# A change to a kernel

A Trainium2 kernel in raw Bass. Each change is traced through the code before it is run; then its result is given, and at the end why.

## The inputs

From the reference program:

~~~python
kernel_name = 'mk_xattn_ffn_d4_seqx_r8_7c3b1a'
~~~

The reference program's inputs, by name, type and shape:

~~~text
x: float32 [64, 64, 128]
ctx_1024: float32 [64, 64, 128]
itok_BxS2_0_2047: int32 [64, 64]
mask_Bx16xSxS2_ff0: float32 [64, 16, 64, 64]
mask_1x1xSxS2_ik1: int32 [1, 1, 64, 64]
L0_xattn_W_q: float32 [128, 256]
L0_xattn_W_k: float32 [128, 256]
L0_xattn_W_v: float32 [128, 128]
L0_xattn_W_o: float32 [128, 128]
L0_xattn_lambda_q1: float32 [16, 8]
L0_xattn_lambda_k1: float32 [16, 8]
L0_xattn_lambda_q2: float32 [16, 8]
L0_xattn_lambda_k2: float32 [16, 8]
L0_xattn_rms_scale: float32 [8]
L0_ffn_ln1_g: float32 [128]
L0_ffn_ln1_b: float32 [128]
L0_ffn_w1: float32 [512, 128]
L0_ffn_b1: float32 [512]
L0_ffn_ln2_g: float32 [512]
L0_ffn_ln2_b: float32 [512]
L0_ffn_w2: float32 [128, 512]
L0_ffn_b2: float32 [128]
L1_xattn_wq: float32 [128, 128]
L1_xattn_bq: float32 [128]
L1_xattn_wk: float32 [128, 128]
L1_xattn_bk: float32 [128]
L1_xattn_wv: float32 [128, 128]
L1_xattn_bv: float32 [128]
L1_xattn_wo: float32 [128, 128]
L1_xattn_bo: float32 [128]
L1_ffn_w_router: float32 [128, 8]
L1_ffn_w_up: float32 [7, 128, 512]
L1_ffn_w_gate: float32 [7, 128, 512]
L1_ffn_w_down: float32 [7, 512, 128]
L1_ffn_ws_up: float32 [128, 512]
L1_ffn_ws_gate: float32 [128, 512]
L1_ffn_ws_down: float32 [512, 128]
L2_xattn_Wq_w: float32 [128, 128]
L2_xattn_Wq_b: float32 [128]
L2_xattn_Wk_w: float32 [128, 128]
L2_xattn_Wk_b: float32 [128]
L2_xattn_Wv_w: float32 [128, 128]
L2_xattn_Wv_b: float32 [128]
L2_xattn_Wo_w: float32 [128, 128]
L2_xattn_Wo_b: float32 [128]
L2_ffn_Wr: float32 [128, 64]
L2_ffn_br: float32 [64]
L2_ffn_Wup: float32 [64, 128, 32]
L2_ffn_bup: float32 [64, 32]
L2_ffn_Wgate: float32 [64, 128, 32]
L2_ffn_bgate: float32 [64, 32]
L2_ffn_Wdown: float32 [64, 32, 128]
L2_ffn_bdown: float32 [64, 128]
L3_xattn_Wq: float32 [128, 128]
L3_xattn_bq: float32 [128]
L3_xattn_Wk: float32 [128, 128]
L3_xattn_bk: float32 [128]
L3_xattn_Wv: float32 [128, 128]
L3_xattn_bv: float32 [128]
L3_xattn_Wo: float32 [128, 128]
L3_xattn_bo: float32 [128]
L3_ffn_gate_w: float32 [64, 128]
L3_ffn_gate_bias: float32 [64]
L3_ffn_w_gate: float32 [64, 128, 64]
L3_ffn_w_up: float32 [64, 128, 64]
L3_ffn_w_down: float32 [64, 64, 128]
~~~

## The kernel

This version passes the check below. Parts that the changes do not touch are left out, as marked.

~~~python
from contextlib import ExitStack
import concourse.bass as bass
from concourse import mybir
ALU = mybir.AluOpType
ACT = mybir.ActivationFunctionType
AX = mybir.AxisListType
F32 = mybir.dt.float32
BF16 = mybir.dt.bfloat16
I32 = mybir.dt.int32
U32 = mybir.dt.uint32
P = 128
BATCH, SEQ, D = 64, 64, 128
TOK = BATCH * SEQ
NT = TOK // P
HEADS, DH = 16, 8
# ... lines 16 to 18 left out
class Memory:
    def __init__(self, nc, stack):
        self.nc, self.stack, self.part, self.sems = nc, stack, "", []
        sb = self.kept
# ... lines 23 to 25 left out
        self.ident = sb("ident", [P, P], F32)
        self.identb = sb("identb", [P, P], BF16)
# ... lines 28 to 34 left out
    def kept(self, name, shape, dt):
        return self.stack.enter_context(self.nc.sbuf_tensor("kept_" + name, shape, dt))
# ... lines 37 to 50 left out
def wait_past(eng, sem, value):
    if not isinstance(value, int) or value > 0:
        eng.wait_ge(sem, value)
# ... lines 54 to 106 left out
def layer_norm(nc, m, part, to_xT=True, router=None, rows=None, also=None, measured=True):
    m.part = part
    with ExitStack() as own:
# ... lines 110 to 114 left out
        psT = own.enter_context(nc.psum_tensor(part + "psT", [P, 2, 512], F32))
# ... lines 116 to 126 left out
        with nc.Block() as block:
# ... lines 128 to 182 left out
            def _(act):
# ... lines 184 to 187 left out
                def take(g, u, n):
                    act.wait_ge(hatT_ready, g + 1)
                    if router:
                        wait_past(act, hatT_copied, 2 * (g - 1))
                        act.activation(hatT[:, u, :], psT[:, u, :], ACT.Copy).then_inc(hatT_taken, 1)
                        return
                    act.activation(m.xT[:, bass.ds(512 * g, 512)], psT[:, u, :], ACT.Copy).then_inc(hatT_taken, 1)
                peeled(act, groups, take)
            @block.tensor
            def _(pe):
                if not to_xT:
                    return
                def turn(g, u, n):
                    pe.wait_ge(hat_ready, g + 1)
                    wait_past(pe, hatT_taken, g - 1)
                    for j in range(4):
                        last = pe.transpose(psT[:, u, j * D:(j + 1) * D], xh[:, u, j, :], m.ident[:, :])
                    last.then_inc(hatT_ready, 1)
# ... lines 206 to 216 left out
HV = 16
LAMBDA_INIT = 0.8
WIDTH = 64
REGIONS = 8
def attention(nc, m, part, norm, wq, wk, wv, wo=None, bq=None, bk=None, bv=None, bo=None,
# ... lines 222 to 225 left out
    M = NT * CH
    VW = D // CH
    W = VW // (2 * REGIONS // 2)
    LS = 2 if diff else 1
    LP = LS + 1
    with ExitStack() as own:
        def sb(name, shape, dt=F32):
            return own.enter_context(nc.sbuf_tensor(f"{part}_{name}", shape, dt))
        def pb(name, shape, dt=F32):
            return own.enter_context(nc.psum_tensor(f"{part}_{name}", shape, dt))
# ... lines 236 to 240 left out
        RW = 2 * (W + 1)
        WIDE = max(RW, WIDTH)
        VZ = sb("VZ", [P, 2, REGIONS * RW + WIDE - RW])
# ... lines 244 to 247 left out
        On = sb("On", [P, 2 * HV // 2, W])
        if diff:
# ... lines 250 to 252 left out
            Z = sb("Z", [P, 2, 2, 512])
            mx2 = sb("mx2", [P, 2, HV])
        else:
            Wo, OT = sb("Wo", [P, D]), sb("OT", [P, P])
            bqc, bkc, bvc = sb("bq", [P, 1]), sb("bk", [P, 1]), sb("bv", [P, 1])
            bvm, bias = sb("bvm", [P, P]), sb("bias", [P, D])
# ... lines 259 to 262 left out
        def loads(sp):
# ... lines 264 to 266 left out
            if not diff:
                sp.dma_start(Wo[:, :], wo).then_inc(loaded, 16)
                for column, b in ((bqc, bq), (bkc, bk), (bvc, bv)):
                    sp.dma_start(column[:, :], b.rearrange("(p a) -> p a", a=1)).then_inc(loaded, 16)
                sp.dma_start(bias[:, :], bo.partition_broadcast(P)).then_inc(loaded, 16)
# ... lines 272 to 279 left out
        psS = pb("psS", [P, 4, 512])
        psT = pb("psT", [P, 2, 512])
        psP = pb("psP", [P, 512])
        psO = pb("psO", [P, 512])
# ... lines 284 to 286 left out
        chained, prepared = m.sem("chained"), m.sem("prepared")
        staged, carried, qk_done, qk_taken, v_done, v_taken = (m.sem(n) for n in (
            "staged", "carried", "qk_done", "qk_taken", "v_done", "v_taken"))
        scored, s_taken, shifted, exped, turned, pt_ready = (m.sem(n) for n in (
            "scored", "s_taken", "shifted", "exped", "turned", "pt_ready"))
        maxed, summed, inverted, normed, folded, ot_taken = (m.sem(n) for n in (
            "maxed", "summed", "inverted", "normed", "folded", "ot_taken"))
        biased, y_ready, x_added = m.sem("biased"), m.sem("y_ready"), m.sem("x_added")
        dots_ready, lam_exps, mask_in, half_in = m.sem("dots_ready"), m.sem("lam_exps"), *(
# ... lines 296 to 299 left out
        PERIOD = 4
        run = lambda eng, stages: pipelined(eng, M, stages, period=PERIOD)
# ... lines 302 to 304 left out
        with nc.Block() as block:
            @block.sync
            def _(sp):
                if diff:
                    def load_masks(i, s, n):
                        wait_past(sp, s_taken, 2 * (i - 3))
                        c = s % 2
                        for b in range(2):
                            src = add_mask[bass.ds(2 * tile_of(s, n) + b, 1), 8 * c:8 * c + 8, :, :]
                            sp.dma_start(amask[0:SEQ, s, b, :, :], src.rearrange("a h q k -> (a q) h k")).then_inc(half_in[s], 16)
                    def repeat_masks(i, s, n):
                        sp.wait_ge(half_in[s], 32 * n + 32)
                        sp.dma_start(amask[SEQ:P, s, :, :, :], amask[0:SEQ, s, :, :, :]).then_inc(mask_in[s], 16)
                    run(sp, [(2, load_masks), (0, repeat_masks)])
            @block.gpsimd
            def _(pool):
                pool.memset(spare[:, :], 0.0).then_inc(carried, 1)
                pool.wait_ge(carried, 1)
                pool.wait_ge(prepared, 2)
                pool.wait_ge(m.ctx_in, 16)
                def stage_ctx(i, s, n):
# ... lines 326 to 329 left out
                    pool.tensor_copy(cst[:, s % 2, :, :, :], tokens.unsqueeze(2).broadcast_to([P, 2, 2, SEQ])).then_inc(staged, 1)
                    if not diff:
                        mine = m.X[:, bass.ds(i, 1), :].rearrange("p a d -> p (a d)")
                        pool.tensor_tensor(mine, mine, bias[:, :], ALU.add).then_inc(biased, 1)
                def shift_masked(i, s, n):
                    for a in range(2):
                        pool.wait_ge(maxed, 2 * i + a + 1)
                        wait_past(pool, turned, 2 * i - 3 + a)
                        pool.tensor_tensor(E[:, s % 2, a, :].rearrange("p (v k) -> p v k", k=SEQ), Z[:, s % 2, a, :].rearrange("p (v k) -> p v k", k=SEQ),
                                           mx2[:, s % 2, 8 * a:8 * a + 8].unsqueeze(2).broadcast_to([P, 8, SEQ]), ALU.subtract).then_inc(shifted, 1)
                run(pool, [(1, stage_ctx)] + ([(1, shift_masked)] if diff else []))
            @block.tensor
            def _(pe):
                if not diff:
                    pe.wait_ge(prepared, 1)
                    pe.matmul(psO[:, 0:D], bvm[:, :], Wo[:, :], start=True, stop=True).then_inc(dots_ready, 1)
                pe.wait_ge(prepared, 2)
                pe.wait_ge(m.ctx_in, 16)
                def project_qk(i, s, n):
# ... lines 349 to 354 left out
                def project_v(i, s, n):
# ... lines 356 to 364 left out
                def score(i, s, n):
                    pe.wait_ge(qk_taken, i + 1)
                    for a in range(2):
                        wait_past(pe, s_free, 2 * i - 1 + a)
                        for g in (2 * a, 2 * a + 1):
                            rows = slice(32 * g, 32 * g + 32)
                            for b in range(2):
                                last = pe.matmul(psS[:, g, b * P:b * P + P], QM[rows, s % 2, b, :, :].rearrange("p h q -> p (h q)"),
                                                 KM[rows, s % 2, b, :, :].rearrange("p j k -> p (j k)"), start=True, stop=True)
                        last.then_inc(scored, 1)
                def turn(i, s, n):
                    for a in range(2):
                        pe.wait_ge(exped, 2 * i + a + 1)
                        wait_past(pe, pt_ready, 2 * i - 1 + a)
                        for r in range(4):
                            last = pe.transpose(psT[:, a, r * P:r * P + P], E[:, s % 2, a, r * P:r * P + P], m.ident[:, :])
                        last.then_inc(turned, 1)
                def weigh(i, s, n):
# ... lines 383 to 385 left out
                    for r in range(REGIONS):
                        last = pe.matmul(psO[:, r * RW:r * RW + WIDE], PT[:, s % 2, 2 * (r % 4) + r // 4, :],
                                         VZ[:, s % 2, r * RW:r * RW + WIDE], start=True, stop=True)
                    last.then_inc(summed, 1)
                def fold(i, s, n):
                    pe.wait_ge(normed, i + 1)
                    for b in range(2):
                        mine = On[:, 8 * b:8 * b + 8, :].rearrange("p r w -> p (r w)")
                        if diff:
                            last = pe.matmul(psO[64 * b:64 * b + 64, OTP], m.fold[:, :], mine, start=True, stop=True)
                        else:
                            last = pe.matmul(psO[:, SUMS + 64 * b:SUMS + 64 * b + 64], mine, m.fold[:, :], start=True, stop=True)
                    last.then_inc(folded, 1)
                def project_out(i, s, n):
                    pe.wait_ge(ot_taken, i + 1)
                    pe.matmul(psO[:, 0:D], OT[:, :], Wo[:, :], start=True, stop=True).then_inc(y_ready, 1)
                if diff:
                    run(pe, [(LS, score), (-2, fold), (LP, project_qk), (0, project_v), (0, turn), (-1, weigh)])
                else:
                    run(pe, [(LS, score), (LP, project_qk), (-2, fold), (0, project_v), (-2, project_out), (0, turn), (-1, weigh)])
            @block.scalar
            def _(act):
                if diff:
                    act.wait_ge(dots_ready, 1)
                    act.activation(lamv[:, 0, 0:HEADS], lamv[:, 1, 0:HEADS], ACT.Exp)
                    act.activation(lamv[:, 2, 0:HEADS], lamv[:, 3, 0:HEADS], ACT.Exp).then_inc(lam_exps, 1)
                def take_v(i, s, n):
# ... lines 413 to 416 left out
                    for j in range(2):
                        last = act.activation(regions(s % 2)[:, :, j, 0:W], v[:, :, j, :], ACT.Copy, scale=m.half_mask[:, j:j + 1])
                    last.then_inc(v_taken, 1)
                def exponent(i, s, n):
                    for a in range(2):
                        act.wait_ge(shifted, 2 * i + a + 1)
                        act.activation(E[:, s % 2, a, :], E[:, s % 2, a, :], ACT.Exp,
                                       scale=1.0 if diff else QK_SCALE).then_inc(exped, 1)
                def take_pt(i, s, n):
                    wait_past(act, summed, i - 1)
                    for a in range(2):
                        act.wait_ge(turned, 2 * i + a + 1)
                        act.activation(PT[:, s % 2, 4 * a:4 * a + 4, :].rearrange("p r q -> p (r q)"), psT[:, a, :], ACT.Copy).then_inc(pt_ready, 1)
                def take_o(i, s, n):
                    act.wait_ge(folded, i + 1)
                    if diff:
                        c = s % 2
                        act.activation(Oall[:, bass.ds(tile_of(s, n), 1), VW * c:VW * c + VW].rearrange("p a d -> p (a d)"), psO[:, OTP],
                                       ACT.Copy).then_inc(ot_taken, 1)
                        return
                    wait_past(act, y_ready, i)
                    act.activation(OT[:, :], psO[:, OTP], ACT.Copy).then_inc(ot_taken, 1)
                run(act, [(-2, take_o), (1, exponent), (0, take_pt), (0, take_v)])
            @block.vector
            def _(dve):
                chain = Chain(dve, chained)
                chain.link(dve.memset(VZ[:, :, :], 1.0))
# ... lines 444 to 453 left out
                if diff:
# ... lines 455 to 459 left out
                    last.then_inc(dots_ready, 1)
# ... lines 461 to 467 left out
                    dve.memset(rs[:, :], 0.0).then_inc(prepared, 2)
                else:
                    chain.link(dve.memset(bvm[:, :], 1.0))
                    dve.tensor_scalar(bvm[:, :], bvm[:, :], bvc[:, 0:1], None, ALU.mult).then_inc(prepared, 1)
                    dve.wait_ge(dots_ready, 1)
                    dve.tensor_tensor(bias[:, :], bias[:, :], psO[:, 0:D], ALU.add).then_inc(prepared, 1)
                def take_qk(i, s, n):
# ... lines 475 to 485 left out
                def add_masks(i, s, n):
                    dve.wait_ge(mask_in[s], 16 * n + 16)
                    wait_past(dve, shifted, 2 * (i - 1))
                    for a in range(2):
                        dve.wait_ge(scored, 2 * i + a + 1)
                        by_batch = lambda v: v.rearrange("p g (b w) -> p g b w", b=2)
                        dve.tensor_tensor(by_batch(Z[:, s % 2, a, :].rearrange("p (g w) -> p g w", g=2)), by_batch(psS[:, 2 * a:2 * a + 2, 0:256]),
                                          amask[:, s, :, 4 * a:4 * a + 4, :].rearrange("p b (g j) k -> p g b (j k)", j=2),
                                          ALU.add).then_inc(s_taken, 1)
                    for a in range(2):
                        dve.wait_ge(s_taken, 2 * i + a + 1)
                        dve.tensor_reduce(mx2[:, s % 2, 8 * a:8 * a + 8], Z[:, s % 2, a, :].rearrange("p (v k) -> p v k", k=SEQ),
                                          AX.X, ALU.max).then_inc(maxed, 1)
                def shift(i, s, n):
                    banks = [psS[:, 2 * a:2 * a + 2, 0:256].rearrange("p g (v k) -> p g v k", k=SEQ) for a in range(2)]
                    tops = [mx[:, 8 * a:8 * a + 8].rearrange("p (g v) -> p g v", g=2) for a in range(2)]
                    passes = 4 if keep_mask is not None else 2
                    if keep_mask is not None:
                        m3 = drop[:, :].unsqueeze(1).unsqueeze(1).broadcast_to([P, 2, 4, SEQ])
                        n3 = neg[:, :].unsqueeze(1).unsqueeze(1).broadcast_to([P, 2, 4, SEQ])
                        for a in range(2):
                            dve.wait_ge(scored, 2 * i + a + 1)
                            dve.memset(carrier[:, a:a + 1], 0.0)
                            dve.copy_predicated(banks[a], m3, n3).then_inc(maxed, 1)
                    for a in range(2):
                        if keep_mask is not None:
                            dve.wait_ge(maxed, passes * i + a + 1)
                        else:
                            dve.wait_ge(scored, 2 * i + a + 1)
                            wait_past(dve, shifted, 2 * i)
                        dve.tensor_reduce(tops[a], banks[a], AX.X, ALU.max).then_inc(maxed, 1)
                    for a in range(2):
                        dve.wait_ge(maxed, passes * i + passes - 1 + a)
                        wait_past(dve, turned, 2 * i - 3 + a)
                        last = dve.tensor_tensor(E[:, s % 2, a, :].rearrange("p (g v k) -> p g v k", g=2, k=SEQ), banks[a],
                                                 tops[a].unsqueeze(3).broadcast_to([P, 2, 4, SEQ]), ALU.subtract)
                        last.then_inc(shifted, 1)
                def norm(i, s, n):
# ... lines 524 to 527 left out
                    if diff:
                        dve.tensor_tensor(rs[:, :], rs[:, :], coef[:, s % 2, :, :].rearrange("p b r -> p (b r)"), ALU.mult).then_inc(inverted, 1)
                        dve.wait_ge(inverted, 2 * i + 2)
                        dve.tensor_tensor(On[:, :, :], O_[:, :, 0:W], rs[:, :].unsqueeze(2).broadcast_to([P, HV, W]), ALU.mult).then_inc(normed, 1)
                        return
                    dve.tensor_tensor(inv[:, :, :], rs[:, :].unsqueeze(2).broadcast_to([P, HV, 2]),
                                      m.half_mask[:, :].unsqueeze(1).broadcast_to([P, HV, 2]), ALU.mult).then_inc(inverted, 1)
                    dve.wait_ge(inverted, 2 * i + 2)
                    dve.tensor_tensor(On[:, :, :].rearrange("p r (h d) -> p r h d", d=DH), O_[:, :, 0:W].rearrange("p r (h d) -> p r h d", d=DH),
                                      inv[:, :, :].unsqueeze(3).broadcast_to([P, HV, 2, DH]), ALU.mult).then_inc(normed, 1)
                def residual(i, s, n):
                    dve.wait_ge(y_ready, i + 1)
                    dve.wait_ge(biased, i + 1)
                    dve.tensor_tensor(m.X[:, i, :], m.X[:, i, :], psO[:, 0:D], ALU.add).then_inc(x_added, 1)
                def measure(i, s, n):
                    dve.wait_ge(x_added, i + 1)
                    dve.bn_stats(m.stats[:, i, :], m.X[:, i, :])
                if diff:
                    run(dve, [(-2, norm), (LS, add_masks), (LP, take_qk)])
                else:
                    run(dve, [(-2, norm), (1, shift), (-2, residual), (LP, take_qk), (-3, measure)])
def attention_rows(nc, m, part, norm, wq, wk, wv, wo, bq, bk, bv, bo, keep_mask=None):
    m.part = part
    PAIRS = HEADS // 2
    PW = 2 * (DH + 1)
    OW = PAIRS * PW
    with ExitStack() as own:
        def sb(name, shape, dt=F32):
            return own.enter_context(nc.sbuf_tensor(f"{part}_{name}", shape, dt))
        def pb(name, shape, dt=F32):
            return own.enter_context(nc.psum_tensor(f"{part}_{name}", shape, dt))
        Wq, Wk, Wv, Wo = sb("Wq", [P, D]), sb("Wk", [P, D]), sb("Wv", [P, D]), sb("Wo", [P, D])
        bqc, bkc, bvc = sb("bq", [P, 1]), sb("bk", [P, 1]), sb("bv", [P, 1])
        bvm, bias = sb("bvm", [P, P]), sb("bias", [P, D])
        mask4 = sb("mask4", [P, 4])
        cst = sb("cst", [P, 2, 2, 2, SEQ])
        Q, K = sb("Q", [P, 2, P]), sb("K", [P, 2, P])
        KM = sb("KM", [P, 2, 4, P])
        VZ = sb("VZ", [P, 2 * PAIRS, 2, DH + 1])
        Z = sb("Z", [P, 2, 512])
        ET = sb("ET", [P, PAIRS, P])
        mx, rs = sb("mx", [P, HEADS]), sb("rs", [P, HEADS])
        On, OT = sb("On", [P, HEADS, DH]), sb("OT", [P, P])
# ... lines 571 to 577 stand in the diff
            sp.dma_start(Wq[:, :], wq).then_inc(loaded, 16)
            sp.dma_start(Wk[:, :], wk).then_inc(loaded, 16)
            sp.dma_start(Wv[:, :], wv).then_inc(loaded, 16)
            sp.dma_start(Wo[:, :], wo).then_inc(loaded, 16)
            for column, b in ((bqc, bq), (bkc, bk), (bvc, bv)):
                sp.dma_start(column[:, :], b.rearrange("(p a) -> p a", a=1)).then_inc(loaded, 16)
            sp.dma_start(bias[:, :], bo.partition_broadcast(P)).then_inc(loaded, 16)
            if keep_mask is not None:
                for h in range(2):
                    sp.dma_start(keep[64 * h:64 * h + 64, :], keep_mask[0, 0]).then_inc(loaded, 16)
# ... lines 588 to 598 stand in the diff
        scored, maxed, shifted, turned, exped = (m.sem(n) for n in ("scored", "maxed", "shifted", "turned", "exped"))
        summed, inverted, normed, o_turned, o_taken = (m.sem(n) for n in ("summed", "inverted", "normed", "o_turned", "o_taken"))
        y_ready, x_added = m.sem("y_ready"), m.sem("x_added")
        LOADS = 16 * (8 + (2 if keep_mask is not None else 0))
        run = lambda eng, stages: pipelined(eng, NT, stages)
        at_most = lambda v: min(v, NT) if isinstance(v, int) else v
        with nc.Block() as block:
            @block.gpsimd
            def _(pool):
                pool.memset(spare[:, :], 0.0).then_inc(carried, 1)
                pool.wait_ge(carried, 1)
                pool.wait_ge(prepared, 2)
                pool.wait_ge(m.ctx_in, 16)
                def stage_ctx(i, s, n):
# ... lines 613 to 616 left out
                    pool.tensor_copy(cst[:, s, :, :, :], tokens.unsqueeze(2).broadcast_to([P, 2, 2, SEQ])).then_inc(staged, 1)
                    mine = m.X[:, bass.ds(i, 1), :].rearrange("p a d -> p (a d)")
                    pool.tensor_tensor(mine, mine, bias[:, :], ALU.add).then_inc(biased, 1)
                def part_heads(i, s, n):
                    pool.wait_ge(qk_taken, 2 * i + 2)
                    wait_past(pool, scored, i - 1)
                    pool.tensor_tensor(KM[:, s, :, :], K[:, s, :].unsqueeze(1).broadcast_to([P, 4, P]),
                                       mask4[:, :].unsqueeze(2).broadcast_to([P, 4, P]), ALU.mult).then_inc(km_ready, 1)
                run(pool, [(1, stage_ctx), (1, part_heads)])
# ... lines 626 to 632 stand in the diff
                    wait_past(pe, v_taken, 2 * (i - 1))
                    wait_past(pe, qk_taken, 2 * i)
                    pe.matmul(psP[:, 0:P], Wq[:, :], m.xT[:, bass.ds(P * i, P)], start=True, stop=True)
                    pe.matmul(psP[:, P:2 * P], Wk[:, :], m.ctxT[:, bass.ds(P * i, P)], start=True, stop=True).then_inc(qk_done, 1)
                def project_v(i, s, n):
                    pe.wait_ge(staged, i + 1)
                    pe.wait_ge(qk_taken, 2 * at_most(i + 2))
                    for b in range(2):
                        last = pe.matmul(psP[:, 256 + b * P:256 + b * P + P], cst[:, s, b, :, :].rearrange("p t k -> p (t k)"),
                                         Wv[:, :], start=True, stop=True)
                    last.then_inc(v_done, 1)
                def score(i, s, n):
                    pe.wait_ge(km_ready, i + 1)
# ... lines 646 to 652 stand in the diff
                            chans = slice(32 * g, 32 * g + 32)
                            last = pe.matmul(psS[rows, g, 0:256], Q[chans, s, rows], KM[chans, s, :, rows],
                                             start=keep_mask is None, stop=True)
                    last.then_inc(scored, 1)
# ... lines 657 to 684 stand in the diff
                def take_qk(i, s, n):
                    act.wait_ge(qk_done, i + 1)
                    wait_past(act, scored, i - 1)
                    act.activation(K[:, s, :], psP[:, P:2 * P], ACT.Identity, bias=bkc[:, 0:1]).then_inc(qk_taken, 1)
                    act.activation(Q[:, s, :], psP[:, 0:P], ACT.Identity, bias=bqc[:, 0:1]).then_inc(qk_taken, 1)
                def take_v(i, s, n):
                    act.wait_ge(v_done, i + 1)
                    wait_past(act, summed, i)
                    v = psP[:, 256:512].rearrange("p (r j d) -> p r j d", j=2, d=DH)
                    for j in range(2):
                        act.activation(VZ[:, :, j, 0:DH], v[:, :, j, :], ACT.Copy, scale=m.half_mask[:, j:j + 1]).then_inc(v_taken, 1)
                def exponent(a):
# ... lines 697 to 710 stand in the diff
                chain.link(dve.memset(VZ[:, :, :, :], 0.0))
                for j in range(2):
                    dve.memset(VZ[64 * j:64 * j + 64, :, j, DH:DH + 1], 1.0)
                    dve.tensor_scalar(mask4[:, 2 * j:2 * j + 2], m.head_mask[:, 0:2], m.head_mask[:, 2 + j:3 + j], None, ALU.mult)
                chain.link(dve.memset(bvm[:, :], 1.0))
                dve.wait_ge(loaded, LOADS)
# ... lines 717 to 729 stand in the diff
                    dve.wait_ge(scored, i + 1)
                    wait_past(dve, shifted, 2 * i)
                    dve.tensor_reduce(mx[:, :].rearrange("p (g v) -> p g v", v=4), psS[:, :, 0:256].rearrange("p g (v k) -> p g v k", k=SEQ),
                                      AX.X, ALU.max).then_inc(maxed, 1)
                    if keep_mask is not None:
                        dve.wait_ge(maxed, 2 * i + 1)
                        dve.tensor_scalar(mx[:, :], mx[:, :], floor[:, 0:1], None, ALU.max).then_inc(maxed, 1)
                def shift(a):
                    def half(i, s, n):
                        dve.wait_ge(maxed, STEPS * (i + 1))
                        wait_past(dve, turned, 2 * i - 1 + a)
                        out = Z[:, a, :].rearrange("p (g v k) -> p g v k", g=2, k=SEQ)
                        tops = mx[:, 8 * a:8 * a + 8].rearrange("p (g v) -> p g v", v=4).unsqueeze(3).broadcast_to([P, 2, 4, SEQ])
                        if keep_mask is not None:
                            dve.scalar_tensor_tensor(out, scores(a), floor[:, 0:1], tops, ALU.max, ALU.subtract).then_inc(shifted, 1)
                        else:
                            dve.tensor_tensor(out, scores(a), tops, ALU.subtract).then_inc(shifted, 1)
                    return half
                def weigh_down(i, s, n):
                    dve.wait_ge(summed, i + 1)
                    wait_past(dve, o_turned, i)
                    dve.reciprocal(rs[:, :], O_[:, :, DH]).then_inc(inverted, 1)
                    dve.wait_ge(inverted, i + 1)
                    dve.tensor_tensor(On[:, :, :], O_[:, :, 0:DH], rs[:, :].unsqueeze(2).broadcast_to([P, HEADS, DH]), ALU.mult).then_inc(normed, 1)
                def residual(i, s, n):
# ... lines 755 to 765 stand in the diff
        def sb(name, shape, dt=F32):
            return own.enter_context(nc.sbuf_tensor(f"{part}_{name}", shape, dt))
        Wo, sc = sb("Wo", [P, D]), sb("sc", [P, 1])
        sq, inv = sb("sq", [P, NT * D]), sb("inv", [P, NT * HEADS])
        On, OT = sb("On", [P, 2, HEADS, DH]), sb("OT", [P, 2, P])
        psT = own.enter_context(nc.psum_tensor(part + "_psT", [P, 2, 512], F32))
        psY = own.enter_context(nc.psum_tensor(part + "_psY", [P, 2, 512], F32))
        loaded, chained, ms_ready, rms_ready = m.sem("loaded"), m.sem("chained"), m.sem("ms_ready"), m.sem("rms_ready")
        normed, turned, ot_ready, y_ready, x_added = (m.sem(n) for n in ("normed", "turned", "ot_ready", "y_ready", "x_added"))
        wo_scaled = m.sem("wo_scaled")
        with nc.Block() as block:
            @block.sync
            def _(sp):
                sp.dma_start(Wo[:, :], wo).then_inc(loaded, 16)
                sp.dma_start(sc[:, :], rms_scale).then_inc(loaded, 16)
            @block.vector
            def _(dve):
# ... lines 783 to 788 left out
                dve.tensor_scalar(Wo[:, :], Wo[:, :], sc[:, 0:1], 1.0 - LAMBDA_INIT, ALU.mult, ALU.mult).then_inc(wo_scaled, 1)
                dve.wait_ge(rms_ready, 1)
                chain.link(dve.reciprocal(inv[:, :], sq[:, 0:NT * HEADS]))
                def norm(i, u, n=None):
                    wait_past(dve, turned, i - 1)
                    dve.tensor_tensor(On[:, u, :, :], Oall[:, bass.ds(i, 1), :].rearrange("p a (h w) -> p (a h) w", w=DH),
                                      inv[:, bass.ds(HEADS * i, HEADS)].unsqueeze(2).broadcast_to([P, HEADS, DH]),
                                      ALU.mult).then_inc(normed, 1)
                def measure(i):
                    dve.wait_ge(x_added, i + 1)
                    dve.bn_stats(m.stats[:, i, :], m.X[:, i, :])
                def residual(i, u, n=None):
                    dve.wait_ge(y_ready, i + 1)
                    dve.tensor_tensor(m.X[:, i, :], m.X[:, i, :], psY[:, u, 0:D], ALU.add).then_inc(x_added, 1)
                def step(i, u, n=None):
                    norm(i, u)
                    residual(i - 1, 1 - u)
                    if not isinstance(i, int) or i > 1:
                        measure(i - 2)
# ... lines 808 to 810 left out
                residual(NT - 1, 1)
                measure(NT - 2)
                measure(NT - 1)
            @block.scalar
            def _(act):
                act.wait_ge(ms_ready, 1)
                act.activation(sq[:, 0:NT * HEADS], inv[:, :], ACT.Sqrt).then_inc(rms_ready, 1)
                def take(i, u, n=None):
                    act.wait_ge(turned, i + 1)
                    wait_past(act, y_ready, i - 1)
                    act.activation(OT[:, u, :], psT[:, u, 0:P], ACT.Copy).then_inc(ot_ready, 1)
                peeled(act, NT, take)
            @block.tensor
            def _(pe):
                pe.wait_ge(wo_scaled, 1)
                def turn(i, u, n=None):
                    pe.wait_ge(normed, i + 1)
                    wait_past(pe, ot_ready, i - 1)
                    pe.transpose(psT[:, u, 0:P], On[:, u, :, :].rearrange("p h w -> p (h w)"), m.ident[:, :]).then_inc(turned, 1)
                def project(i, u, n=None):
                    pe.wait_ge(ot_ready, i + 1)
                    wait_past(pe, x_added, i - 1)
                    pe.matmul(psY[:, u, 0:D], OT[:, u, :], Wo[:, :], start=True, stop=True).then_inc(y_ready, 1)
                def step(i, u, n=None):
                    turn(i, u)
                    project(i - 1, 1 - u)
                turn(0, 0)
# ... lines 838 to 849 left out
def bit_ffn(nc, m, t):
    m.part = "bit"
    C = HID0 // P
    G = NT // 4
    with ExitStack() as own:
        def sb(name, shape, dt=F32):
            return own.enter_context(nc.sbuf_tensor(f"bit_{name}", shape, dt))
        def pb(name, shape, dt=F32):
            return own.enter_context(nc.psum_tensor(f"bit_{name}", shape, dt))
# ... lines 859 to 883 left out
        psT = pb("psT", [P, 2, 1024], BF16)
        psH = pb("psH", [P, 4, HID0])
        psY = pb("psY", [P, 2, 512])
# ... lines 887 to 891 left out
        n_ready, hq_ready, hq_turned, hqT_ready, down_ready, x_added = (m.sem(n) for n in (
            "n_ready", "hq_ready", "hq_turned", "hqT_ready", "down_ready", "x_added"))
        affined, rounded, xn_ready, x_affined = m.sem("affined"), m.sem("rounded"), m.sem("xn_ready"), m.sem("x_affined")
        PAIRS = NT // 2
        LOADS = 16 * 8
        with nc.Block() as block:
            @block.vector
            def _(dve):
# ... lines 900 to 911 left out
                chain.link(dve.tensor_scalar(wmean[:, :], psY[:, 0, 0:2], 1.0 / (HID0 * D), EPS, ALU.mult, ALU.max))
# ... lines 913 to 920 left out
                dve.tensor_copy(w1T[:, :], psT[:, 0, 0:HID0])
                dve.tensor_copy(w2T[:, :, :], psT[:, 1, 0:HID0].rearrange("p (c d) -> p c d", c=C)).then_inc(wT_ready, 1)
# ... lines 923 to 947 left out
                def bias(g, u, n):
# ... lines 949 to 953 left out
                def measure(g, u, n):
# ... lines 955 to 957 left out
                pipelined(dve, G, [(1, quantise), (2, normalise_x), (0, bias), (-1, measure)])
# ... lines 959 to 979 left out
                def residual(k, s, n):
                    dve.wait_ge(down_ready, k + 1)
                    wait_past(dve, x_added, 2 * k)
                    for j in range(2):
                        last = dve.scalar_tensor_tensor(y[:, j, :], psY[:, s % 2, j * D:j * D + D], undo2[:, s, j:j + 1], b2[:, :], ALU.mult, ALU.add)
                    last.then_inc(x_added, 1)
                    dve.wait_ge(x_added, 2 * k + 1)
                    tiles = m.X[:, bass.ds(2 * k, 2), :]
                    dve.tensor_tensor(tiles, tiles, y[:, :, :], ALU.add).then_inc(x_added, 1)
                def measure_x(k, s, n):
                    dve.wait_ge(x_added, 2 * k + 2)
# ... lines 991 to 1010 left out
            def _(act):
                act.wait_ge(r_in, 1)
                act.activation(R[:, :], tmp[:, :], ACT.Sqrt).then_inc(r_out, 1)
                def take(g, u, n):
                    act.wait_ge(xq_turned, g + 1)
                    wait_past(act, up_ready, 4 * (g - 1))
                    act.activation(xqT[:, u, :], psT[:, u, 0:4 * D], ACT.Copy).then_inc(xqT_ready, 1)
# ... lines 1018 to 1027 left out
                def normalise(k, s, n):
                    wait_past(act, hq_ready, k - 3)
                    for j in range(2):
                        last = act.activation(hn[:, s, j, :], H[:, bass.ds(2 * k + j, 1), :].rearrange("p a h -> p (a h)"), ACT.Identity,
                                              bias=shift2[:, bass.ds(2 * k + j, 1)], scale=rstd2[:, bass.ds(2 * k + j, 1)])
                    last.then_inc(n_ready, 1)
                def to_integers(k, s, n):
                    act.wait_ge(rounded, k + 1)
                    wait_past(act, hq_turned, k - 1)
                    act.activation(hq[:, s % 2, :], hn[:, s, :, :].rearrange("p j h -> p (j h)"), ACT.Identity, bias=minus[:, 0:1]).then_inc(hq_ready, 1)
                def take_h(k, s, n):
                    act.wait_ge(hq_turned, k + 1)
                    wait_past(act, down_ready, k - 1)
                    act.activation(hqT[:, s % 2, :], psT[:, s % 2, :], ACT.Copy).then_inc(hqT_ready, 1)
                pipelined(act, PAIRS, [(-1, take_h), (2, normalise), (0, to_integers)], period=4)
            @block.tensor
            def _(pe):
                pe.wait_ge(wsum_ready, 1)
                pe.matmul(psY[:, 0, 0:2], ones[:, :], wsum[:, :], start=True, stop=True).then_inc(wtot_ready, 1)
# ... lines 1047 to 1053 left out
                def turn(g, u, n):
                    pe.wait_ge(xq_ready, g + 1)
                    wait_past(pe, xqT_ready, g - 1)
                    for j in range(4):
                        last = pe.transpose(psT[:, u, j * D:j * D + D], xq[:, u, j * D:j * D + D], m.identb[:, :])
                    last.then_inc(xq_turned, 1)
# ... lines 1060 to 1071 left out
                def down(k, s, n):
                    pe.wait_ge(hqT_ready, k + 1)
                    wait_past(pe, x_added, 2 * (k - 1))
# ... lines 1075 to 1082 left out
BLOCKS = (TOK + EXP1 * (P - 1)) // P
def expert_ffn(nc, m, t):
    C, G = HID1 // P, NT // 4
# ... lines 1086 to 1088 left out
    with ExitStack() as own:
        def sb(name, shape, dt=F32):
            return own.enter_context(nc.sbuf_tensor(f"ex_{name}", shape, dt))
        def pb(name, shape, dt=F32):
            return own.enter_context(nc.psum_tensor(f"ex_{name}", shape, dt))
# ... lines 1094 to 1103 left out
        top, total, weight = sb("top", [P, NT]), sb("total", [P, NT]), sb("weight", [P, NT])
# ... lines 1105 to 1109 left out
        S = sb("S", [P, NT, D])
# ... lines 1111 to 1126 left out
        psX, psY = pb("psX", [P, 512]), pb("psY", [P, 512])
        chained, shifted, exped = (m.sem(n) for n in ("chained", "shifted", "exped"))
# ... lines 1129 to 1150 left out
        def shared_take(act, g, half):
            act.wait_ge(down_done, C * g + C)
            act.activation(S[:, bass.ds(4 * g, 4), :].rearrange("p j d -> p (j d)"), psH[:, half, :], ACT.Copy).then_inc(s_written, 1)
# ... lines 1154 to 1159 left out
        with nc.Block() as block:
            @block.sync
            def _(sp):
                sp.wait_ge(zeroed, 1)
                sp.dma_start(xs.rearrange("(b p) d -> p b d", p=P), zero[:, :].unsqueeze(1).broadcast_to([P, BLOCKS, D])).then_inc(z_out, 16)
# ... lines 1165 to 1277 left out
        h_turned, ht_ready, y_ready, y_taken = (m.sem(n) for n in ("h_turned", "ht_ready", "y_ready", "y_taken"))
        run = lambda eng, stages: pipelined(eng, BLOCKS, stages, period=4)
        with nc.Block() as block:
# ... lines 1281 to 1292 left out
            def _(pe):
                def turn(b, s, n):
                    pe.wait_ge(x_in[s], 16 * n + 16)
                    wait_past(pe, gt_ready, b)
                    pe.transpose(psX[:, 0:P], row[:, s, :], m.ident[:, :]).then_inc(turned, 1)
# ... lines 1298 to 1347 left out
        asked, gathered, carried, combined, x_added = m.sem("asked"), [m.sem(f"gathered{s}") for s in range(4)], *(
            m.sem(n) for n in ("carried", "combined", "x_added"))
        LATE = range(UNITS, G * C)
        with nc.Block() as block:
# ... lines 1352 to 1375 left out
            def _(dve):
# ... lines 1377 to 1382 left out
                def combine(i, s, n):
                    dve.wait_ge(gathered[s % 4], 16 * (2 * n + s // 4) + 16)
                    dve.wait_ge(s_written, 2 * n + s // 4 + 1)
                    mine = S[:, bass.ds(i, 1), :].rearrange("p a d -> p (a d)")
                    dve.scalar_tensor_tensor(mine, row[:, s % 4, :], weight[:, bass.ds(i, 1)], mine, ALU.mult, ALU.add).then_inc(combined, 1)
                def residual(i, s, n):
                    dve.wait_ge(combined, i + 1)
                    mine = m.X[:, bass.ds(i, 1), :]
                    dve.tensor_tensor(mine, mine, S[:, bass.ds(i, 1), :], ALU.add).then_inc(x_added, 1)
                def measure(i, s, n):
# ... lines 1393 to 1400 left out
def sort_levels():
    run = 2
# ... lines 1403 to 1419 left out
        last = dve.tensor_tensor(o[:, :, way, :, 1 - way, :], a, b, ALU.min)
    return last
def grouped_ffn(nc, m, t):
    C = EXP2 * HID2 // P
    EC = EXP2 // C
    with ExitStack() as own:
        def sb(name, shape, dt=F32, on=own):
            return on.enter_context(nc.sbuf_tensor(f"gr_{name}", shape, dt))
        def pb(name, shape, dt=F32, on=own):
            return on.enter_context(nc.psum_tensor(f"gr_{name}", shape, dt))
# ... lines 1430 to 1433 left out
        SOME = EXP2 // 2
        pick = sb("pick", [3 * SOME, SOME, HID2], BF16)
        with ExitStack() as routing:
            S = sb("S", [P, NT, EXP2], on=routing)
# ... lines 1438 to 1444 left out
            top, total = sb("top", [P, NT], on=routing), sb("total", [P, NT], on=routing)
# ... lines 1446 to 1466 left out
            chained, shifted, exped, s_ready, turned, v_taken, swapped, swap_in = (m.sem(n) for n in (
# ... lines 1468 to 1617 left out
        with ExitStack() as second:
# ... lines 1619 to 1625 left out
            psY = pb("psY", [P, 4, D], on=second)
            chained, part_ready, fs_in, parts_in = (m.sem(n) for n in ("chained", "part_ready", "fs_in", "parts_in"))
            staged, up_ready, silued, gated, h_ready, down_done, x_added = (m.sem(n) for n in (
                "staged", "up_ready", "silued", "gated", "h_ready", "down_done", "x_added"))
            run = lambda eng, stages: pipelined(eng, NT // 4 * C, stages, period=C)
            with nc.Block() as block:
                @block.sync
                def _(sp):
# ... lines 1634 to 1636 left out
                    for n in range(3):
                        sp.wait_ge(part_ready, n + 1)
                        for hf in range(2):
                            for k in range(2):
                                rows = slice(EXP2 * hf + SOME * k, EXP2 * hf + SOME * k + SOME)
# ... lines 1642 to 1650 left out
                def _(dve):
# ... lines 1652 to 1669 left out
                    def residual(q, s, g):
# ... lines 1671 to 1674 left out
                    def measure(q, s, g):
# ... lines 1676 to 1709 left out
ROW = D + EXP3
ACCS = 2
FAR = -1e30
def capacity_ffn(nc, m, t):
    GE = EXP3 // GROUPS3
    rows = nc.dram_tensor("cap_rows", (TOK + P, ROW), F32, kind="Internal").ap()
    accs = [nc.dram_tensor(f"cap_acc{n}", (TOK + P, D), F32, kind="Internal").ap() for n in range(ACCS)]
    tiles_of = lambda table: table[0:TOK, :].rearrange("(n p) d -> n p d", p=P)
    with ExitStack() as own:
        def sb(name, shape, dt=F32, on=own):
            return on.enter_context(nc.sbuf_tensor(f"cap_{name}", shape, dt))
        def pb(name, shape, dt=F32, on=own):
            return on.enter_context(nc.psum_tensor(f"cap_{name}", shape, dt))
# ... lines 1723 to 1726 left out
        with ExitStack() as first:
# ... lines 1728 to 1731 left out
            bias, tri = sb("bias", [P, EXP3], on=first), sb("tri", [P, GROUPS3, GROUPS3], on=first)
            hi, lo, a = (sb(n, [P, NT, GROUPS3, GE // 2], on=first) for n in ("hi", "lo", "a"))
            gt, eq = (sb(n, [P, NT, GROUPS3, GROUPS3], on=first) for n in ("gt", "eq"))
            score, pen = sb("score", [P, NT, GROUPS3], on=first), sb("pen", [P, NT, GROUPS3], on=first)
            st, rp, t8 = sb("st", [P, 4, EXP3], on=first), sb("rp", [P, 4, EXP3], on=first), sb("t8", [P, 4, 8], on=first)
            M = sb("M", [P, EXP3, NT], on=first)
# ... lines 1738 to 1871 left out
        with ExitStack() as second:
# ... lines 1873 to 1880 left out
            Y = sb("Y", [P, 4, D], on=second)
            psQ, psT, psU, psY = (pb(n, [P, 2, 512], on=second) for n in ("psQ", "psT", "psU", "psY"))
            slots_in, prepared, picked, found, chained, turned, gt_ready, up_ready, silued, h_ready, down_ready, y_ready = (m.sem(n) for n in (
# ... lines 1884 to 1887 left out
            run = lambda eng, stages: pipelined(eng, EXP3, stages, period=8)
            with nc.Block() as block:
# ... lines 1890 to 1945 left out
                def _(act):
# ... lines 1947 to 1954 left out
                    def weigh(e, s, n):
# ... lines 1956 to 1960 left out
                def _(pe):
                    def pick(e, s, n):
                        pe.wait_ge(prepared, turn_of(s, n) + 1)
                        wait_past(pe, found, e - 1)
                        rows = slice(32 * (s % 4), 32 * (s % 4) + 32)
                        pe.matmul(psQ[:, s % 2, 0:P], past_end[rows, s // 4, :], more[rows, s // 4, :], start=True, stop=True).then_inc(picked, 1)
                    def turn(e, s, n):
                        pe.wait_ge(gx_in[s % 4], 16 * turn_of(s, n) + 16)
                        wait_past(pe, gt_ready, e - 1)
                        pe.transpose(psT[:, s % 2, 0:P], GX[:, s % 4, 0:D], m.ident[:, :]).then_inc(turned, 1)
# ... lines 1971 to 1982 left out
        with ExitStack() as third:
            PARTS = 4
            S = sb("sums", [P, ACCS, NT, D], on=third)
            in_ = [m.sem(f"in{q}") for q in range(PARTS)]
            x_added, stored = m.sem("x_added"), m.sem("stored")
            tiles = [slice(NT // PARTS * q, NT // PARTS * (q + 1)) for q in range(PARTS)]
            with nc.Block() as block:
# ... lines 1990 to 1996 left out
                def _(dve):
                    for q in range(PARTS):
                        dve.wait_ge(in_[q], 16 * ACCS)
                        for n in range(ACCS):
                            if n:
                                dve.wait_ge(x_added, ACCS * q + n)
                            mine = m.X[:, tiles[q], :]
# ... lines 2004 to 2073 left out
~~~

## The check

Each version is built for the chip and then run in the instruction-level simulator with its race detector on. The run must end, and the outputs must be finite and agree with the reference within bounds. A version can fail by a data race, a semaphore race, a deadlock, NaN or inf, wrong values, a read of memory that it has not written, or a refusal by the build. The simulator fills memory that was never written with NaN and refuses most reads of bytes that still belong to an earlier tile.

## Change 1, to the kernel above

~~~diff
--- before.py
+++ after.py
@@ -571,7 +571,7 @@
         spare = sb("spare", [P, 1])
         if keep_mask is not None:
             keep, dropped = sb("keep", [P, SEQ], I32), sb("dropped", [P, SEQ])
-            far = sb("far", [P, 4, SEQ], BF16)
+            far = sb("far", [P, 8, SEQ], BF16)
             some, floor = sb("some", [P, 1]), sb("floor", [P, 2])
         loaded = m.sem("loaded")
         def loads(sp):
@@ -588,11 +588,12 @@
         layer_norm(nc, m, norm, also=loads)
         m.part = part
         psS = pb("psS", [P, 4, 512])
-        psT = pb("psT", [P, 2, 512])
+        psT = pb("psT", [P, 512])
         psP = pb("psP", [P, 512])
         psO = pb("psO", [P, 512])
+        psY = pb("psY", [P, 512])
         O_ = psO[:, 0:OW].rearrange("p (h w) -> p h w", w=DH + 1)
-        TURNED, Y = slice(256, 384), slice(384, 512)
+        TURNED, Y = slice(0, P), slice(P, 2 * P)
         chained, prepared, dots_ready = m.sem("chained"), m.sem("prepared"), m.sem("dots_ready")
         staged, carried, biased, km_ready = (m.sem(n) for n in ("staged", "carried", "biased", "km_ready"))
         qk_done, qk_taken, v_done, v_taken = (m.sem(n) for n in ("qk_done", "qk_taken", "v_done", "v_taken"))
@@ -626,7 +627,7 @@
             @block.tensor
             def _(pe):
                 pe.wait_ge(prepared, 1)
-                pe.matmul(psO[:, Y], bvm[:, :], Wo[:, :], start=True, stop=True).then_inc(dots_ready, 1)
+                pe.matmul(psY[:, Y], bvm[:, :], Wo[:, :], start=True, stop=True).then_inc(dots_ready, 1)
                 pe.wait_ge(prepared, 2)
                 pe.wait_ge(m.ctx_in, 16)
                 def project_qk(i, s, n):
@@ -646,7 +647,7 @@
                     wait_past(pe, shifted, 2 * i)
                     if keep_mask is not None:
                         for g in range(4):
-                            pe.matmul(psS[:, g, 0:256], m.identb[:, :], far[:, :, :].rearrange("p v k -> p (v k)"), start=True, stop=False)
+                            pe.matmul(psS[:, g, 0:256], m.identb[:, :], far[:, 0:4, :].rearrange("p v k -> p (v k)"), start=True, stop=False)
                     for b in range(2):
                         rows = slice(64 * b, 64 * b + 64)
                         for g in range(4):
@@ -657,28 +658,31 @@
                 def turn(a):
                     def half(i, s, n):
                         pe.wait_ge(shifted, 2 * i + a + 1)
-                        wait_past(pe, exped, 2 * i - 1 + a)
+                        wait_past(pe, exped, 2 * i + a)
                         for r in range(4):
-                            last = pe.transpose(psT[:, a, r * P:r * P + P], Z[:, a, r * P:r * P + P], m.ident[:, :])
+                            last = pe.transpose(psT[:, r * P:r * P + P], Z[:, a, r * P:r * P + P], m.ident[:, :])
                         last.then_inc(turned, 1)
                     return half
                 def weigh(i, s, n):
                     pe.wait_ge(exped, 2 * i + 2)
                     pe.wait_ge(v_taken, 2 * i + 2)
-                    wait_past(pe, x_added, i)
-                    for r in range(PAIRS):
-                        for b in range(2):
-                            rows = slice(64 * b, 64 * b + 64)
-                            last = pe.matmul(psO[rows, r * PW:r * PW + PW], ET[:, r, rows],
-                                             VZ[:, PAIRS * b + r, :, :].rearrange("p j w -> p (j w)"), start=True, stop=True)
+                    wait_past(pe, normed, i)
+                    for a in range(2):
+                        for r in range(4):
+                            t = 4 * a + r
+                            for b in range(2):
+                                rows = slice(64 * b, 64 * b + 64)
+                                last = pe.matmul(psO[rows, t * PW:t * PW + PW], ET[:, 4 * a + r, rows],
+                                                 VZ[:, PAIRS * b + t, :, :].rearrange("p j w -> p (j w)"), start=True, stop=True)
                     last.then_inc(summed, 1)
                 def turn_o(i, s, n):
                     pe.wait_ge(normed, i + 1)
-                    pe.transpose(psO[:, TURNED], On[:, :, :].rearrange("p h d -> p (h d)"), m.ident[:, :]).then_inc(o_turned, 1)
+                    wait_past(pe, x_added, i)
+                    pe.transpose(psY[:, TURNED], On[:, :, :].rearrange("p h d -> p (h d)"), m.ident[:, :]).then_inc(o_turned, 1)
                 def project_out(i, s, n):
                     pe.wait_ge(o_taken, i + 1)
-                    pe.matmul(psO[:, Y], OT[:, :], Wo[:, :], start=True, stop=True).then_inc(y_ready, 1)
-                run(pe, [(-1, weigh), (0, turn(0)), (-1, turn_o), (0, project_v), (1, score), (-1, project_out), (0, turn(1)), (2, project_qk)])
+                    pe.matmul(psY[:, Y], OT[:, :], Wo[:, :], start=True, stop=True).then_inc(y_ready, 1)
+                run(pe, [(-1, weigh), (0, turn(0)), (-2, project_out), (0, project_v), (1, score), (0, turn(1)), (-1, turn_o), (2, project_qk)])
             @block.scalar
             def _(act):
                 act.wait_ge(prepared, 2)
@@ -697,14 +701,14 @@
                     def half(i, s, n):
                         act.wait_ge(turned, 2 * i + a + 1)
                         wait_past(act, summed, i)
-                        act.activation(ET[:, 4 * a:4 * a + 4, :].rearrange("p r q -> p (r q)"), psT[:, a, :], ACT.Exp,
+                        act.activation(ET[:, 4 * a:4 * a + 4, :].rearrange("p r q -> p (r q)"), psT[:, :], ACT.Exp,
                                        scale=QK_SCALE).then_inc(exped, 1)
                     return half
                 def take_o(i, s, n):
                     act.wait_ge(o_turned, i + 1)
                     wait_past(act, y_ready, i)
-                    act.activation(OT[:, :], psO[:, TURNED], ACT.Copy).then_inc(o_taken, 1)
-                run(act, [(1, take_qk), (-1, take_o), (0, exponent(0)), (0, take_v), (0, exponent(1))])
+                    act.activation(OT[:, :], psY[:, TURNED], ACT.Copy).then_inc(o_taken, 1)
+                run(act, [(1, take_qk), (-2, take_o), (0, exponent(0)), (0, take_v), (0, exponent(1))])
             @block.vector
             def _(dve):
                 chain = Chain(dve, chained)
@@ -717,13 +721,13 @@
                 if keep_mask is not None:
                     chain.link(dve.tensor_scalar(dropped[:, :], keep[:, :], 0, None, ALU.is_equal))
                     chain.link(dve.tensor_reduce(some[:, :], dropped[:, :], AX.X, ALU.max))
-                    dve.tensor_scalar(far[:, :, :], dropped[:, :].unsqueeze(1).broadcast_to([P, 4, SEQ]), -2.0 ** 96, None, ALU.mult)
+                    dve.tensor_scalar(far[:, :, :], dropped[:, :].unsqueeze(1).broadcast_to([P, 8, SEQ]), -2.0 ** 96, None, ALU.mult)
                     dve.tensor_scalar(floor[:, 1:2], some[:, :], -1e6 / QK_SCALE, None, ALU.mult)
                     chain.link(dve.tensor_scalar(floor[:, 0:1], some[:, :], 1.0, 3e38, ALU.subtract, ALU.mult))
                     chain.link(dve.tensor_tensor(floor[:, 0:1], floor[:, 0:1], floor[:, 1:2], ALU.add))
                 dve.tensor_scalar(bvm[:, :], bvm[:, :], bvc[:, 0:1], None, ALU.mult).then_inc(prepared, 1)
                 dve.wait_ge(dots_ready, 1)
-                dve.tensor_tensor(bias[:, :], bias[:, :], psO[:, Y], ALU.add).then_inc(prepared, 1)
+                dve.tensor_tensor(bias[:, :], bias[:, :], psY[:, Y], ALU.add).then_inc(prepared, 1)
                 scores = lambda a: psS[:, 2 * a:2 * a + 2, 0:256].rearrange("p g (v k) -> p g v k", k=SEQ)
                 STEPS = 2 if keep_mask is not None else 1
                 def top(i, s, n):
@@ -755,11 +759,11 @@
                     dve.wait_ge(y_ready, i + 1)
                     dve.wait_ge(biased, i + 1)
                     mine = m.X[:, bass.ds(i, 1), :].rearrange("p a d -> p (a d)")
-                    dve.tensor_tensor(mine, mine, psO[:, Y], ALU.add).then_inc(x_added, 1)
+                    dve.tensor_tensor(mine, mine, psY[:, Y], ALU.add).then_inc(x_added, 1)
                 def measure(i, s, n):
                     dve.wait_ge(x_added, i + 1)
                     dve.bn_stats(m.stats[:, bass.ds(i, 1), :].rearrange("p a w -> p (a w)"), m.X[:, bass.ds(i, 1), :].rearrange("p a d -> p (a d)"))
-                run(dve, [(0, top), (0, shift(0)), (-1, weigh_down), (0, shift(1)), (-1, residual), (-2, measure)])
+                run(dve, [(0, top), (0, shift(0)), (0, shift(1)), (-1, weigh_down), (-3, measure), (-2, residual)])
 def differential_out(nc, m, part, Oall, wo, rms_scale):
     m.part = part
     with ExitStack() as own:
~~~

### Trace

1. The diff, hunk by hunk.
- `far` grows from `[P, 4, SEQ]` to `[P, 8, SEQ]` BF16, 512 more bytes per partition.
- `psT` shrinks to `[P, 512]`; `psY` `[P, 512]` is new; `TURNED` becomes columns 0:128 and `Y` 128:256.
- The opening bias matmul writes `psY`.
- The mask matmul reads `far[:, 0:4, :]`.
- PE: `turn` uses one bank and waits `exped` 2i + a; `weigh` waits `normed` instead of `x_added` and loops over a, r; `turn_o` waits `x_added`; `project_out` moves to lag -2; `turn_o` moves behind `turn(1)`.
- ACT: the exponents read `psT[:, :]`; `take_o` reads `psY` at lag -2.
- DVE: `far` is filled with 8 copies; `bias` and `residual` read `psY[:, Y]`; `residual` is at -2 and `measure` at -3, listed before it; both shifts come before `weigh_down`.

2. PSUM space. Before: `psS` 4 banks, `psT` 2, `psP` 1, `psO` 1, total 8. After: 4 + 1 + 1 + 1 + 1 = 8. The Trainium skill gives 8 banks of 512 fp32 per partition, so the total fits exactly as before. SBUF growth is 512 bytes; no total can be formed.

3. `far`. Is the mask operand still fully written? The DVE writes `[P, 8, SEQ]` from a broadcast of `dropped` over 8; the matmul reads copies 0 to 3, 256 columns, matching `psS[:, g, 0:256]`. All 8 copies are equal, so values are unchanged. The fill precedes the `prepared` increments on the DVE, and its neighbours that are chained stay so. Closed.

4. `weigh` arithmetic. t = 4a + r runs over 0 to 7, PAIRS = 8. It uses `ET[:, 4 * a + r, rows]`, `VZ[:, PAIRS * b + t, ...]` and output columns 18t to 18t + 17; t = 7 ends at 144 = `OW`. This is the old loop with r renamed. Each matmul has `start=True, stop=True`, so clearing the written bits of the bank harms no open accumulation. The b split changes output partitions only, contraction is over all 128, so the writes are column tiles and not row tiles. Closed.

5. `psT` with one bank. Can `turn` overwrite scores not yet exponentiated? Exponents increment in the order exp0(0) = 1, exp1(0) = 2, exp0(1) = 3. turn0(0) waits for 0, skipped; turn1(0) waits for 1, so exp0(0) has read. turn0(1) waits for 2, turn1(1) for 3; at i = 31, 62 and 63. Each exponent waits `turned` 2i + a + 1. PE and ACT never share the bank at once. Operand: 512 columns into `ET[:, 4a:4a+4, :]`, 4 × 128 = 512. Closed.

6. `psO`. Does dropping `x_added` from `weigh` leave a reader unprotected? The only remaining reader is `weigh_down`, which reads `O_` in the reciprocal and in the multiply. The multiply follows `dve.wait_ge(inverted, i + 1)` and increments `normed`. `weigh(i)` waits `normed` i, so both reads of i - 1 are done. In the other direction `weigh_down` waits `summed` i + 1. `Y` and `TURNED` no longer live there. `ET` and `VZ` overwrites wait `summed` i in ACT. Closed.

7. `psY`, a bank shared by PE writes, the ACT read of `TURNED` and the DVE read of `Y`. The skill says different columns of one bank still collide, so the whole bank needs an order. Sequence for i: `turn_o(i)` waits `x_added` i, so residual(i-1) has read; `take_o(i)` waits `o_turned` i + 1; `project_out(i)` waits `o_taken` i + 1; `residual(i)` waits `y_ready` i + 1; `turn_o(i+1)` waits `x_added` i + 1. That is one closed chain of four accesses with no pair overlapping. The opening: the matmul raises `dots_ready`, the DVE reads and raises `prepared` to 2, and PE waits for 2. At i = 0 the wait for 0 is skipped, with nobody left to wait for. Closed.

8. `OT` and `On`. `take_o(i)` waits `y_ready` i, so project_out(i-1) has read `OT`. `weigh_down(i)` waits `o_turned` i before rewriting `rs` and `On`; that implies `normed` i, so the earlier read of `rs` is finished too. Closed.

9. Deadlock, by trips. Trip t on PE: weigh(t-1), turn0(t), project_out(t-2), project_v(t), score(t+1), turn1(t), turn_o(t-1), project_qk(t+2). Trip t on ACT: take_qk(t+1), take_o(t-2), exp0(t), take_v(t), exp1(t). Trip t on DVE: top(t), shift0(t), shift1(t), weigh_down(t-1), measure(t-3), residual(t-2).
Trip 0: turn0(0) needs shift0(0), which needs score(0), issued at trip -1. project_v(0) needs `qk_taken` 4: take_qk(1), fed by project_qk(1) of trip -1. score(1) needs `shifted` 2, and shift1(0) waits for `turned` 0. turn1(0) needs exp0(0), which needs turn0(0). project_qk(2) needs `v_taken` 2, by take_v(0) after project_v(0).

10. Middle trip t = 10. weigh(9) needs `exped` 20 and `v_taken` 20, from ACT trip 9, and `normed` 9 from DVE trip 9. turn0(10) needs `shifted` 21, where shift0 needs `turned` 19. project_out(8) needs take_o(8), ACT trip 10, which needs turn_o(8) of PE trip 9 and `y_ready` 8 from trip 9. score(11) needs `shifted` 22; shift1(10) waits `turned` 20, trip 9. It also needs `km_ready` 12, from part_heads(11) after take_qk(11) in ACT trip 10. turn1(10) needs `exped` 21; exp0(10) needs `summed` 10, from weigh(9) at the head of this trip. turn_o(9) needs `normed` 10, from weigh_down(9) behind shift1(10), and `x_added` 9 from residual(8), whose `y_ready` 9 is project_out(8), earlier in this PE trip. Between them on DVE stands measure(7), needing `x_added` 8 from DVE trip 9. No cycle.

11. The end. Trip 32: weigh(31), project_out(30), turn_o(31) with `x_added` 31 from residual(30). Trip 33: project_out(31), take_o(31), residual(31). Trip 34: measure(31), needing `x_added` 32. project_v(31) waits `qk_taken` 2·min(33, 32) = 64, which is reached. Closed.

12. Do moved stages break `psP`, `Z` or the score bank? `psP`: project_v(31) rewrites after weigh(30) has waited `v_taken` 62; this order is kept. `Z[:, a, :]`: shift waits `turned` 2i - 1 + a, i.e. the same half's turn of i - 1. `psS` and `mx` both hang on `shifted`, whose order shift0, shift1 is unchanged. Closed.

13. residual waits `biased` i + 1; measure(i) waits `x_added` i + 1 and still runs a trip after its residual, so the DVE read after write is covered by a semaphore. All waits are on counters incremented by one engine each. Closed.

14. The lags widen to -3 on the DVE; the body of `pipelined` is left out. None of the stages whose lag moved uses `s`, and the branch of `attention` without `diff` lists lags -3 to 2 for the same helper. A peeling quirk cannot be judged from the printed lines.

15. Weighing: no fault was found. The riskiest new access is `turn_o` writing `psY` beside the DVE's read of `Y`; `wait_past(pe, x_added, i)` closes it. The forecast is a pass, with residual risk in the unseen helper.

Verdict before the run: it passes the check (chance of passing: 91 in 100).

### Result

The version passed the check. It also gave the right result on a Trainium2 chip.

## Why change 1 passed

A near version deadlocked:

~~~text
DeadlockException: Deadlock detected!
simulate(): machine quiescent with 11 timeline(s) still parked — deadlock:
  Core 0: DVE waits for PE, PE waits for DVE.
  The program has branches, so an instruction said to be still to come may never run.
  Core 0: DVE is stuck at I-5470 (EventSemaphore, just before kernel.py:762): at1_y_ready (Sem129) is 0 and must be >= 1. PE I-4886 (Matmult, kernel.py:684) would add 1, but comes 1 instruction after I-4884, where PE is stuck; 7 more instructions would add to it.
[cut]
~~~

From that version to this one:

~~~diff
--- before.py
+++ after.py
@@ -683,5 +683,5 @@
                     pe.wait_ge(o_taken, i + 1)
                     pe.matmul(psY[:, Y], OT[:, :], Wo[:, :], start=True, stop=True).then_inc(y_ready, 1)
-                run(pe, [(-1, weigh), (0, turn(0)), (0, project_v), (1, score), (0, turn(1)), (-1, turn_o), (-2, project_out), (2, project_qk)])
+                run(pe, [(-1, weigh), (0, turn(0)), (-2, project_out), (0, project_v), (1, score), (0, turn(1)), (-1, turn_o), (2, project_qk)])
             @block.scalar
             def _(act):
~~~

The risky place is the shared bank `psY`. Per the Trainium skill, two engines on one bank and quadrant collide even at different columns, so `turn_o(i)` must wait until `residual(i-1)` has read `psY[:, Y]`: `wait_past(pe, x_added, i)`. `take_o`, `project_out` and `residual` follow in turn through `o_turned`, `o_taken` and `y_ready`.

That wait restricts PE order: `residual(i-1)` needs `y_ready` i, which `project_out(i-1)` raises. At trip t PE runs `(-1, turn_o)` for tile t-1 and `(-2, project_out)` for tile t-2. The rule, from the code, is that `project_out(t-2)` must be issued before `turn_o(t-1)`. Here it stands right after `turn(0)`, ahead of it.

The near version lists `(-1, turn_o), (-2, project_out)`. In trip 2, `turn_o(1)` waits for `x_added` 1, due from `residual(0)`; that waits for `y_ready` 1, due from `project_out(0)`, which PE has queued behind the blocked wait. The message fits: DVE needs `at1_y_ready` at 1 and sees 0, and the Matmult that would add it comes 1 instruction after I-4884, where PE is stuck. The printed part of the message does not name the wait at I-4884, but it says that PE waits for DVE; `normed` 2 comes from `weigh_down(1)`, which DVE runs before the stuck `residual(0)`, so of the two DVE counters that `turn_o(1)` waits for, `x_added` is left.

The trace in hindsight. The forecast was right. Step 10 decided it: `turn_o(9)` needs `x_added` 9 from `residual(8)`, whose `y_ready` 9 comes from `project_out(8)`, "earlier in this PE trip". Recounted, that is the order which the near version reverses. Step 7 gave the bank order that makes the wait necessary. Step 14 rested on the left-out body of `pipelined`; the pass settles that its peeling handles these lags here. The trace named no fault.

To carry over. When stages of a software pipeline come to share one PSUM bank through a new wait, follow that wait back through the other engines to its producer, and check that the waiting engine lists the producing stage earlier in the same trip or in a previous one.
